# A change to a kernel

A Trainium2 kernel in raw Bass. Each change is traced through the code before it is run; then its result is given, and at the end why.

## The inputs

From the reference program:

~~~python
kernel_name = 'mk_cond_resid_d1_seqx_r4_8c6c49'
_drawn_inputs = setup_inputs
def setup_inputs(seed: int=0):
    np.random.seed(seed)
    _w = jnp.asarray
    def _rec_inputs():
        import jax
        import jax.numpy as jnp
        _rk = jax.random.key(seed)
        x = -0.0002928 + 1 * jax.random.normal(jax.random.fold_in(_rk, 1), (64, 64, 256), jnp.float32)
        _lenS = 64 - jax.random.randint(jax.random.fold_in(_rk, 7), (64,), 0, max(1, 64 // 4) + 1, jnp.int32)
        _lenS2 = 64 - jax.random.randint(jax.random.fold_in(_rk, 8), (64,), 0, max(1, 64 // 4) + 1, jnp.int32)
        cond_256 = -0.106481 + 1.03144 * jax.random.normal(jax.random.fold_in(_rk, 11), (64, 64), jnp.float32)
        return (x, cond_256)
    x, cond_256 = _rec_inputs()
    def _L0_cond_setup():
        import jax, jax.numpy as jnp
        import numpy as np
        TOP_K = 2
        EPS = 1e-06
        B, S, H, G, E, M = (2, 512, 256, 64, 8, 512)
        key = jax.random.key(seed)
        ks = jax.random.split(key, 16)
        s_h = 1.0 / np.sqrt(H)
        s_g = 1.0 / np.sqrt(G)
        s_m = 1.0 / np.sqrt(M)
        return {'x': jax.random.normal(ks[0], (B, S, H), jnp.float32), 'genre_embed': jax.random.normal(ks[1], (B, 1, G), jnp.float32), 'rms_w': jnp.ones((H,), jnp.float32), 'wg_W': jax.random.normal(ks[2], (H, E), jnp.float32) * s_h, 'wg_b': jnp.zeros((E,), jnp.float32), 'gg_W': jax.random.normal(ks[3], (G, E), jnp.float32) * s_g, 'gg_b': jnp.zeros((E,), jnp.float32), 'W1': jax.random.normal(ks[4], (E, H, M), jnp.float32) * s_h, 'b1': jnp.zeros((E, M), jnp.float32), 'W2': jax.random.normal(ks[5], (E, M, M), jnp.float32) * s_m, 'b2': jnp.zeros((E, M), jnp.float32), 'W3': jax.random.normal(ks[6], (E, M, H), jnp.float32) * s_m, 'b3': jnp.zeros((E, H), jnp.float32)}
    _L0_cond_all = _L0_cond_setup()
    _L0_cond_in = {k: v for k, v in _L0_cond_all.items() if k in ('rms_w', 'wg_W', 'wg_b', 'gg_W', 'gg_b', 'W1', 'b1', 'W2', 'b2', 'W3', 'b3')}
    del _L0_cond_all
    return {'x': x, 'cond_256': cond_256, 'L0_cond_rms_w': _L0_cond_in['rms_w'], 'L0_cond_wg_W': _L0_cond_in['wg_W'], 'L0_cond_wg_b': _L0_cond_in['wg_b'], 'L0_cond_gg_W': _L0_cond_in['gg_W'], 'L0_cond_gg_b': _L0_cond_in['gg_b'], 'L0_cond_W1': _L0_cond_in['W1'], 'L0_cond_b1': _L0_cond_in['b1'], 'L0_cond_W2': _L0_cond_in['W2'], 'L0_cond_b2': _L0_cond_in['b2'], 'L0_cond_W3': _L0_cond_in['W3'], 'L0_cond_b3': _L0_cond_in['b3']}
def setup_inputs(seed=0):
    import zlib
    import numpy as np
    out = dict(_drawn_inputs(seed))
    spreads = {'L0_cond_rms_w': (1.0, 0.2),
     'L0_cond_wg_b': (0.0, 0.1),
     'L0_cond_gg_b': (0.0, 0.1),
     'L0_cond_b1': (0.0, 0.32),
     'L0_cond_b2': (0.0, 0.1),
     'L0_cond_b3': (0.0, 0.1)}
    factors = {}
    for name, (base, spread) in spreads.items():
        noise = np.random.default_rng([zlib.crc32(name.encode()), seed]).standard_normal(out[name].shape)
        drawn = base * np.exp(spread * noise) if base else spread * noise
        out[name] = jnp.asarray(drawn.astype(out[name].dtype))
    for name, factor in factors.items():
        out[name] = (out[name] * factor).astype(out[name].dtype)
    return out
~~~

## The kernel

This version passes the check below. Parts that the changes do not touch are left out, as marked.

~~~python
from contextlib import ExitStack
import concourse.bass as bass
from concourse import mybir
ALU = mybir.AluOpType
ACT = mybir.ActivationFunctionType
AX = mybir.AxisListType
RED = bass.bass_isa.ReduceOp
F32 = mybir.dt.float32
F16 = mybir.dt.float16
I32 = mybir.dt.int32
U32 = mybir.dt.uint32
P = 128
E = 8
H = 256
M = 512
N = 4096
J = N // P
G = 64
KH = H // P
KM = M // P
T = 256
SUB = T // P
TILES = (2 * N - E) // T + E
COLS = TILES * SUB
MAXT = N // T
RING = 3
GROUPS = TILES // RING
assert TILES % RING == 0
CHUNK = 2048
CHUNKS = 2 * E
WE = 2 * CHUNK
W1_AT, W3_AT, W2_AT = 0, KH * M, KH * M + KM * H
STAGES = 3
PRM = 12 + H
TOP_LOG = 15
WSCALE = float(2.0 ** 14)
EPS = 1e-6
# ... lines 38 to 61 stand in the diff
QUAD = 4
Q4 = J // 4
def build_moe(nc, x, small_in, cond_in, weights, b3, out):
    with ExitStack() as ctx:
        def sb(name, shape, dt):
            return ctx.enter_context(nc.sbuf_tensor(name, shape, dt))
        def sem(name):
            return ctx.enter_context(nc.semaphore(name))
        w_hi = sb("w_hi", [P, E * WE], F16)
        w_lo = sb("w_lo", [P, E * WE], F16)
        stage = sb("stage", [P, STAGES, CHUNK], F32)
        prm = sb("prm", [P, E, PRM], F32)
        area = sb("area", [P, J * H], F32)
        ident = sb("ident", [P, P], F32)
        tab_from = sb("tab_from", [P, COLS], I32)
# ... lines 77 to 82 stand in the diff
        cprm = sb("cprm", [P, RING, PRM], F32)
        behind = sb("behind", [P, P], F16)
        ones16 = sb("ones16", [P, P], F16)
        iota_r = sb("iota_r", [P, T], F16)
        iota_c = sb("iota_c", [P, TILES], F16)
        packed = sb("packed", [P, KH + KH * E + 2 * E * KM], F32)
        rmsw = packed[:, 0:KH]
        wg_in = packed[:, KH:KH + KH * E].rearrange("p (k e) -> p k e", k=KH)
        bias_in = packed[:, KH + KH * E:].rearrange("p (e c) -> p e c", e=E)
# ... lines 92 to 99 left out
        fsq = sb("fsq", [P, E, 3], F32)
# ... lines 101 to 103 left out
        expo = sb("expo", [P, E, 5], I32)
        scale = sb("scale", [P, E, 5], F32)
        inv_scale = sb("inv_scale", [P, E, 5], F32)
        bound = sb("bound", [P, E, 2], F32)
# ... lines 108 to 111 left out
        rank = sb("rank", [P, E], F32)
        small = sb("small", [P, 7, 16], F32)
        tokv = sb("tokv", [P, J], F32)
        k_tile = sb("k_tile", [P, MAXT], F32)
        i_tile = sb("i_tile", [P, TILES], F32)
        part, whole = small[:, 0, :], small[:, 1, :]
# ... lines 118 to 125 stand in the diff
            return area[:, at[0] - cols:at[0]]
        h1_32, h2_32 = take(KM * T), take(KM * T)
        h1_hi, h1_lo, h2_hi, h2_lo = (take(KM * T // 2).bitcast(F16) for _ in range(4))
        xg = take(RING * SUB * H).rearrange("p (s u h) -> p s u h", s=RING, u=SUB)
        xt_hi, xt_lo = (take(KH * T // 2).bitcast(F16) for _ in range(2))
        y32 = take(SUB * H)
        yb = take(RING * SUB * H).rearrange("p (s u h) -> p s u h", s=RING, u=SUB)
        assert at[0] == J * H
        x_sb = area[:, :].rearrange("p (j h) -> p j h", j=J)
        at[0] = 0
        gate, cand, oh1, oh2, upto = (take(E * J) for _ in range(5))
        second = take(E * J)
        ex = take(E * J + J)
# ... lines 139 to 144 stand in the diff
        slot_f = take(2 * J)
        slot_i = take(2 * J).bitcast(I32)
        part_i = take(2 * J).bitcast(I32)
        wt = take(2 * J)
        wt_h = take(2 * J)
        code, pad, pos_f, wsum = (take(COLS).rearrange("p (u t) -> p u t", u=SUB) for _ in range(4))
        tile16, row_f = take(J).bitcast(F16), take(2 * J)
        pairs = area[:, at[0]:at[0] + 2 * E * J]
        hot_c = take(BATCH * TILES).bitcast(F16).rearrange("p (r n c) -> p r n c", r=2, n=BATCH)
        hot_r = take(BATCH * T).bitcast(F16).rearrange("p (r n c) -> p r n c", r=2, n=BATCH)
        hot_q = take(3 * BATCH * TILES).bitcast(F16).rearrange("p (r n v c) -> p r n v c", r=2, n=BATCH, v=3)
        assert at[0] <= J * H
        def unread(first, n):
            return w_hi[:, first:first + n].bitcast(mybir.dt.bfloat16)
        def chunk_scale(q, a):
            which = 2 if q % 2 else a
            return scale[:, q // 2, which:which + 1]
# ... lines 162 to 171 stand in the diff
            return ap.rearrange("p (e j) -> p j e", e=E)
        def by_half(table):
            return table[:, :].rearrange("p (t u) -> p u t", u=SUB)
        def over_j(ap):
            return ap.unsqueeze(2).to_broadcast([P, E, J])
        def over_e(ap):
            return ap.unsqueeze(1).to_broadcast([P, E, J])
        bank = [ctx.enter_context(nc.psum_tensor(f"bank{b}", [P, 512], F32)) for b in range(8)]
        ps_gate, ps_genre = [bank[6][:, h * P:(h + 1) * P] for h in range(2)], bank[7][:, 0:E]
        ps_sums, ps_whole = bank[7][:, 16:19], bank[7][:, 32:48]
        ps_behind, ps_total = bank[4][:, 0:E * J], bank[4][:, E * J:2 * E * J]
        ps_slots = bank[3][:, 0:3 * COLS].rearrange("p (u c) -> p u c", u=SUB)
        ps_h = [[bank[0], bank[1]], [bank[2], bank[3]]]
        ps_x, ps_y = bank[4], bank[5]
        s_const = sem("s_const")
# ... lines 187 to 193 stand in the diff
        s_xtp = sem("s_xtp")
        s_xts = sem("s_xts")
        s_genre = sem("s_genre")
        s_gmm = sem("s_gmm")
        s_gts = sem("s_gts")
        s_gate = sem("s_gate")
# ... lines 200 to 206 stand in the diff
        s_whole = sem("s_whole")
        s_pool = sem("s_pool")
        s_wsc = sem("s_wsc")
# ... lines 210 to 226 left out
        s_xg = [sem(f"s_xg{s}") for s in range(RING)]
# ... lines 228 to 240 left out
        s_y = sem("s_y")
        s_add = sem("s_add")
# ... lines 243 to 252 stand in the diff
            for c in range(Q4):
                js = J // Q4
                if c == 1:
                    sp.dma_start(packed[:, :], small_in).then_inc(s_small, 16)
# ... lines 257 to 276 stand in the diff
            def link(ins):
                chain[0] += 1
                ins.then_inc(s_pool, 1)
                pool.wait_ge(s_pool, chain[0])
# ... lines 281 to 284 left out
            pool.memset(ones16[:, :], 1.0).then_inc(s_const, 1)
# ... lines 286 to 297 left out
            def power_of_two(to, exponent, square):
                link(pool.tensor_scalar(exponent, square.bitcast(I32), -0.5 * 2.0 ** -MANT, 1.5 * BIAS,
                                        ALU.mult, ALU.add))
                return pool.tensor_scalar(to.bitcast(I32), exponent, float(TOP_LOG), 2.0 ** MANT, ALU.add, ALU.mult)
            def inverse(to, exponent):
                return pool.tensor_scalar(to.bitcast(I32), exponent, -2.0 ** MANT,
                                          (2.0 * BIAS - TOP_LOG) * 2.0 ** MANT, ALU.mult, ALU.add)
            pool.iota(tokv[:, :], pattern=[[1, J]], base=-N // 2, channel_multiplier=J,
                      allow_small_or_imprecise_dtypes=True).then_inc(s_const, 1)
            pool.iota(k_tile[:, :], pattern=[[T, MAXT]], base=0, channel_multiplier=0,
# ... lines 308 to 333 stand in the diff
                pool.wait_ge(s_var, c + 1)
                js = slice(c * J // 4, (c + 1) * J // 4)
# ... lines 336 to 340 left out
            pool.tensor_scalar(xmax4, xmax_all, 4.0, None, ALU.mult)
            link(power_of_two(sx, xexpo, xmax_all))
# ... lines 343 to 349 stand in the diff
                for u in range(SUB):
                    pool.indirect_dma_start(
                        out=xg[:, s, u, :], out_offset=None, in_=x,
                        in_offset=bass.IndirectOffsetOnAxis(ap=rows[:, u:u + 1].bitcast(U32), axis=0),
                    ).then_inc(s_xg[s], 16)
            def copy_parameters(i, s):
                e = pool.value_load(etile[0:1, bass.ds(i, 1)], min_val=0, max_val=E - 1)
                pool.tensor_copy(cprm[:, s, :], prm[:, :, :].rearrange("p e c -> p (e c)")
                                 [:, bass.ds(e * PRM, PRM)]).then_inc(s_prm, 1)
# ... lines 359 to 365 left out
            def step(i, s, first=False, late=None, next2=True, next3=True):
                s2 = (s + 2) % RING
                copy_columns(cto[:, s, :], tab_to, i, s_idx)
                if next3:
                    pool.wait_ge(s_xp, i + 1)
                    copy_columns(cfrom[:, s, :], tab_from, i + 3, s_idx)
                    pool.wait_ge(s_idx, 2 * i + 2)
                    pool.sem_inc(s_own, 1)
                    gather(s, cfrom[:, s, :])
                else:
# ... lines 376 to 382 stand in the diff
                pool.sem_inc(s_own, 1)
                if not first:
                    pool.wait_ge(s_add, i * SUB * 16)
                    pool.sem_inc(s_own, 1)
                if next2:
# ... lines 388 to 394 stand in the diff
                    copy_parameters(i, i)
            pool.wait_ge(s_tab, 1)
            for i in range(2):
                copy_columns(cw[:, i, :], tab_w, i, s_cw)
            pool.wait_ge(s_out0, OUT_PARTS * 16)
            for i in range(PEELED):
                step(i, i % RING, first=(i == 0), late=PARAMETERS_AT.get(i))
# ... lines 402 to 407 left out
            pool.wait_ge(s_add, TILES * SUB * 16)
        @block.scalar
        def _(act):
# ... lines 411 to 417 left out
            def link(ins):
                chain[0] += 1
                ins.then_inc(s_act, 1)
                act.wait_ge(s_act, chain[0])
            def squares(q):
# ... lines 423 to 433 stand in the diff
                    act.activation(junk, staged(q)[:, a * HALF:(a + 1) * HALF], ACT.Square,
                                   accum_out=wsq[:, q // 2, 2 * (q % 2) + a:2 * (q % 2) + a + 1]).then_inc(s_wsq, 1)
            def weight_scales(e):
                act.wait_ge(s_sum, e + 1)
                if e == 0:
                    act.activation(whole, ps_whole, ACT.Copy).then_inc(s_whole, 1)
                act.activation(fsq[:, e, :], ps_sums, ACT.Copy)
                link(act.activation(expo[:, e, 0:3], ps_sums.bitcast(I32), ACT.Identity,
                                    scale=-0.5 * 2.0 ** -MANT, bias=act_bias[:, 0:1]))
                link(act.activation(scale[:, e, 0:3].bitcast(I32), expo[:, e, 0:3], ACT.Identity,
                                    scale=2.0 ** MANT, bias=act_bias[:, 1:2]))
                act.sem_inc(s_wsc, 1)
            def high_parts(q):
                for a in range(2):
                    half = staged(q)[:, a * HALF:(a + 1) * HALF]
                    ins = act.activation(w_hi[:, q * CHUNK + a * HALF:q * CHUNK + (a + 1) * HALF], half, ACT.Copy,
                                         scale=chunk_scale(q, a))
# ... lines 451 to 470 stand in the diff
            def activate(i, slot, layer):
                if layer == 0:
                    act.wait_ge(s_prm, i + 1)
                done, signal, to = ((s_l1, s_h1f, h1_32), (s_l2, s_h2f, h2_32))[layer]
                for b in range(2):
                    act.wait_ge(done, 2 * i + b + 1)
                    for a in range(2):
                        m = 2 * b + a
                        act.activation(to[:, m * T:(m + 1) * T], ps_h[layer][b][:, a * T:(a + 1) * T], ACT.Relu,
                                       bias=cprm[:, slot, 4 + 4 * layer + m:5 + 4 * layer + m],
                                       scale=cprm[:, slot, layer:layer + 1]).then_inc(signal, 1)
            def weigh(i, slot):
                act.wait_ge(s_y32, i + 2)
                act.wait_ge(s_cw, i + 1)
# ... lines 485 to 504 stand in the diff
            act.sem_inc(s_y, 1)
            x_high(0)
# ... lines 507 to 513 stand in the diff
            for s in range(RING):
                i = TILES - RING + s
                step(i, s, next1=i + 1 < TILES, next2=i + 2 < TILES)
        @block.vector
        def _(dve):
            chain = [0]
            def link(ins):
                chain[0] += 1
                ins.then_inc(s_dve, 1)
                dve.wait_ge(s_dve, chain[0])
            def low_parts(q):
                for a in range(2):
                    at_w = q * CHUNK + a * HALF
                    dve.wait_ge(s_whi, 2 * q + a + 1)
                    dve.scalar_tensor_tensor(
# ... lines 529 to 535 stand in the diff
            dve.wait_ge(s_const, 8)
            link(dve.tensor_scalar(tokv[P // 2:P, :], tokv[P // 2:P, :], 1.0, None, ALU.add))
            for k in range(2):
                dve.tensor_copy(values[:, k * J:(k + 1) * J, 0], tokv[:, :])
            def small_inputs():
                dve.wait_ge(s_small, 2 * 16)
                for k in range(KH):
                    for q in range(QUAD):
# ... lines 544 to 550 stand in the diff
                link(dve.tensor_reduce(part.rearrange("p (l e) -> p l e", l=2), bsq, AX.X, ALU.add))
                dve.tensor_scalar(part[:, 0:E], part[:, 0:E], 4.0, None, ALU.mult)
                link(dve.tensor_scalar(part[:, E:], part[:, E:], 2.0, None, ALU.mult))
            def variances(c):
                js = slice(c * J // 4, (c + 1) * J // 4)
                dve.wait_ge(s_ssq, (c + 1) * J // 4)
                dve.tensor_scalar(var[:, js], ssq[:, js], 1.0 / H, EPS, ALU.mult, ALU.add).then_inc(s_var, 1)
# ... lines 558 to 563 left out
            def gates_out(h):
                dve.wait_ge(s_gmm, KH * QUAD * (h + 1))
                dve.tensor_copy(gates_t[:, h, :], bank[4 + h][:, 0:P]).then_inc(s_gts, 1)
            for jq in range(Q4):
                for k in range(KH):
                    u = KH * jq + k
                    dve.wait_ge(s_xtp, u + 1)
                    if u >= XT:
                        dve.wait_ge(s_gmm, u - XT + 1)
                    dve.tensor_copy(xT[:, u % XT, :], bank[u % 4][:, :]).then_inc(s_xts, 1)
# ... lines 574 to 582 left out
                if jq == VARIANCES_AT[-1]:
                    dve.tensor_reduce(xmax, ssq[:, :], AX.X, ALU.max).then_inc(s_norm, 1)
# ... lines 585 to 604 left out
            dve.tensor_tensor(cand_ex[:, 0:E * J].rearrange("p (e j) -> p e j", e=E), ej(gate), over_e(m1),
                              ALU.subtract)
            dve.tensor_tensor(cand_ex[:, E * J:], m2, m1, ALU.subtract).then_inc(s_diff, 1)
            dve.tensor_tensor(sel16, oh1, oh2, ALU.add).then_inc(s_sel, 1)
            dve.wait_ge(s_cnt, 1)
            link(dve.tensor_tensor_scan(upto, restart[:, :], ps_total, 0.0, ALU.mult, ALU.add))
            count = ej(upto)[:, :, J - 1:J]
            link(dve.tensor_tensor(cmp_n.rearrange("p (e k) -> p e k", e=E), count.to_broadcast([P, E, MAXT]),
# ... lines 613 to 623 stand in the diff
            link(dve.tensor_reduce(slot_f.rearrange("p (k j) -> p k j", k=2),
                                   pairs.rearrange("p (k e j) -> p k j e", k=2, e=E), AX.X, ALU.add))
            link(dve.tensor_copy(slot_i, slot_f))
            dve.tensor_scalar(part_i, slot_i, T - 1, None, ALU.bitwise_and)
            link(dve.tensor_scalar(slot_i, slot_i, T.bit_length() - 1, None, ALU.logical_shift_right))
# ... lines 629 to 638 left out
            for b in range(2 * J // BATCH):
# ... lines 640 to 642 left out
                for n in range(BATCH):
                    at_n = b * BATCH + n
                    dve.tensor_scalar(hot_r[:, b % 2, n, :], iota_r[:, :], row_f[:, at_n:at_n + 1], None, ALU.is_equal)
                link(dve.tensor_tensor(hot_c[:, b % 2], iota_c[:, :].unsqueeze(1).to_broadcast([P, BATCH, TILES]),
                                       tile16[:, ns].unsqueeze(2).to_broadcast([P, BATCH, TILES]), ALU.is_equal))
                ins = dve.tensor_tensor(hot_q[:, b % 2],
                                        hot_c[:, b % 2].unsqueeze(2).to_broadcast([P, BATCH, 3, TILES]),
                                        values[:, ns, :].unsqueeze(3).to_broadcast([P, BATCH, 3, TILES]), ALU.mult)
# ... lines 651 to 657 stand in the diff
            inv = ps_slots.rearrange("p u (v t) -> p u v t", v=3)
            link(dve.tensor_scalar(pos_f, inv[:, :, 0, :], 0.0, None, ALU.is_gt))
            link(dve.scalar_tensor_tensor(code, inv[:, :, 0, :], float(N // 2), pos_f, ALU.add, ALU.subtract))
            link(dve.tensor_copy(by_half(tab_from), code))
            dve.sem_inc(s_from, 1)
            for q in range(2):
                low_parts(q)
            def tables():
# ... lines 666 to 669 left out
                dve.tensor_scalar(by_half(tab_w), wsum, 1.0 / WSCALE, None, ALU.mult).then_inc(s_tab, 1)
            def x_low(i):
                dve.wait_ge(s_xhi, i + 1)
                dve.scalar_tensor_tensor(xt_lo, ps_x[:, :], sx, xt_hi, ALU.mult, ALU.subtract).then_inc(s_xs, 1)
            def split(i, layer):
                full, half_done, signal = ((s_h1f, s_h1h, s_h1), (s_h2f, s_h2h, s_h2))[layer]
                h, hi, lo = ((h1_32, h1_hi, h1_lo), (h2_32, h2_hi, h2_lo))[layer]
                for b in range(2):
                    cols = slice(b * 2 * T, (b + 1) * 2 * T)
                    dve.wait_ge(full, 4 * i + 2 * b + 2)
                    dve.tensor_copy(hi[:, cols], h[:, cols]).then_inc(half_done, 1)
                    dve.wait_ge(half_done, 2 * i + b + 1)
                    dve.tensor_tensor(lo[:, cols], h[:, cols], hi[:, cols], ALU.subtract).then_inc(signal, 1)
            def finish(i, slot):
                dve.wait_ge(s_l3, i + 1)
                dve.wait_ge(s_y, 2 * i + 1)
                dve.scalar_tensor_tensor(
# ... lines 687 to 713 stand in the diff
            for s in range(RING):
                i = TILES - RING + s
# ... lines 716 to 724 stand in the diff
                    u = KH * jq + k
                    if u >= 4:
                        pe.wait_ge(s_xts, u - 3)
                    for d in range(4):
                        ins = nc.tensor.transpose(bank[u % 4][:, d * P:(d + 1) * P],
                                                  x_sb[:, 4 * jq + d, k * P:(k + 1) * P], ident[:, :])
                    ins.then_inc(s_xtp, 1)
            def gates(jq):
                q = jq % QUAD
                for k in range(KH):
# ... lines 735 to 741 left out
                    ins.then_inc(s_gmm, 1)
# ... lines 743 to 745 left out
            def weight_sums(e):
                pe.wait_ge(s_wsq, 4 * (e + 1))
                if e == 0:
                    pe.wait_ge(s_norm, 1)
                    nc.tensor.matmul(ps_whole, ones32[:, :], part, start=True, stop=True)
                else:
                    pe.wait_ge(s_wsc, e)
                nc.tensor.matmul(ps_sums, ones32[:, :], wsq[:, e, 0:3], start=True, stop=False)
# ... lines 754 to 760 stand in the diff
            nc.tensor.matmul(ps_genre, cond_s, ggw_s, start=True, stop=True).then_inc(s_genre, 1)
            for jq in range(1, Q4):
                transposes(jq)
                gates(jq - 1)
                if jq == QUAD + 1:
# ... lines 766 to 777 stand in the diff
                    for u in range(SUB):
                        ins = nc.tensor.matmul(ps_slots[:, u, :], hot_r[:, b % 2, n, u * P:(u + 1) * P],
                                               hot_q[:, b % 2, n].rearrange("p v c -> p (v c)"),
# ... lines 781 to 788 stand in the diff
                    pe.wait_ge(s_xs, i)
                for k in range(KH):
                    for u in range(SUB):
                        ins = nc.tensor.transpose(ps_x[:, k * T + u * P:k * T + (u + 1) * P],
# ... lines 793 to 796 left out
            def layer(w, first, chunks, parts, banks, signal):
                hi, lo = parts
                for m in range(KM):
                    for k in range(chunks):
                        at_w = first + k * M + m * P
                        cols = slice(k * T, (k + 1) * T)
                        for n, (wp, xp) in enumerate(((w_hi, hi), (w_hi, lo), (w_lo, hi))):
                            ins = nc.tensor.matmul(
                                banks[m // 2][:, (m % 2) * T:(m % 2 + 1) * T], wp[:, bass.ds(w + at_w, P)],
                                xp[:, cols], start=(k == 0 and n == 0), stop=(k == chunks - 1 and n == 2))
                    if m % 2:
# ... lines 808 to 814 stand in the diff
                pe.wait_ge(s_h1, 2 * i + 2)
                layer(w, W2_AT, KM, (h1_hi, h1_lo), ps_h[1], s_l2)
            def layer3(i, w):
                pe.wait_ge(s_h2, 2 * i + 2)
                pe.wait_ge(s_y32, i + 1)
                for u in range(SUB):
                    for k in range(KM):
# ... lines 822 to 828 left out
            def step(i, s, turn, sums=None, next1=True, next2=True):
                w = weights_at(i)
                layer2(i, w)
                if sums is not None:
                    weight_sums(sums)
                if next1:
                    layer1(i + 1, weights_at(i + 1))
# ... lines 836 to 843 stand in the diff
            for i in range(PEELED):
                step(i, i % RING, i // RING, sums=SUMS_AT.get(i))
            wait_lows(pe, CHUNKS - 1)
            with pe.Fori(PEELED // RING, GROUPS - 1, 1) as g:
                for s in range(RING):
                    step(g * RING + s, s, g)
            for s in range(RING):
                i = TILES - RING + s
                step(i, s, GROUPS - 1, next1=i + 1 < TILES, next2=i + 2 < TILES)
def kernel(x, cond_256, L0_cond_rms_w, L0_cond_wg_W, L0_cond_wg_b, L0_cond_gg_W, L0_cond_gg_b,
# ... lines 854 to 866 left out
    packed = np.concatenate([
# ... lines 868 to 884 left out
~~~

## The check

Each version is built for the chip and then run in the instruction-level simulator with its race detector on. The run must end, and the outputs must be finite and agree with the reference within bounds. A version can fail by a data race, a semaphore race, a deadlock, NaN or inf, wrong values, a read of memory that it has not written, or a refusal by the build. The simulator fills memory that was never written with NaN and refuses most reads of bytes that still belong to an earlier tile. The race detector takes semaphore waits and drains, with what follows from them, as order. Queue order serves between TensorE's matmuls and transposes, except in the row-tile case below; on another engine it does not order a compute instruction's write after an earlier compute instruction's read, whatever the distance. It also counts as data races, when nothing orders them, two engines on one PSUM bank and 32-partition quadrant, reads included; two matmuls from different row tiles of one tiling mode into one bank and quadrant; and two Pool instructions in which different Q7 cores both read or both write the same 16 partitions, the cores being counted from each operand's start partition. A wait on an engine's compute instruction covers its earlier compute instructions. Most reads of SBUF or PSUM bytes last written under another tensor's name are refused, padding included.

## Change 1, to the kernel above

~~~diff
--- before.py
+++ after.py
@@ -38,24 +38,27 @@
 FAR = 1 << 20
 BATCH = 8
 HALF = CHUNK // 2
-PEELED = 3 * RING
-EARLY = 5
-SQUARED = 12
-GUEST = {3: ("lo", 2), 4: ("lo", 3), 5: ("lo", 4), 6: ("lo", 5), 7: ("hi", 5), 8: ("lo", 6), 9: ("hi", 6),
-         10: ("lo", 7), 11: ("hi", 7)}
-RINGED = {0: (0, 1, None), 1: (1, 1, None), 2: (2, 1, None), 12: (0, 2, 0), 13: (1, 2, 1), 14: (2, 2, 2),
-          15: (0, 3, 12)}
-BEHIND = {5: 7, 6: 9, 7: 11}
-LOWS_AT = {0: (4, 5), 1: (6, 7), 2: (8, 9), 3: (10, 11, 12), 4: (13,), 5: (14, 15)}
-SQUARES_AT = {0: (12, 13), 1: (14,), 4: (15,)}
-HIGHS_AT = {2: 5, 3: 6, 5: 7}
-SUMS_AT = {2: 6, 5: 7}
-PARAMETERS_AT = {1: 5, 4: 6, 5: 7}
-assert max(LOWS_AT) < PEELED and sorted(GUEST | RINGED) == list(range(CHUNKS))
-assert all(2 * e + 1 in sum((LOWS_AT[i] for i in LOWS_AT if i <= e - 2), ()) for e in range(2, E))
-SUMS_AFTER_BATCH = {1: 2, 4: 3, 7: 4}
+PEELED = 7 * RING
+T_FIRST = 2 * N // T // E
+FRONT = 2
+PACE = 3
+PLACES = 6
+PLACE = [0 if q == CHUNKS - 1 else q % PLACES for q in range(CHUNKS)]
+BEFORE = [max([p for p in range(q) if PLACE[p] == PLACE[q]], default=None) for q in range(CHUNKS)]
+LOWS_AT, SQUARES_AT, SUMS_AT, HIGHS_AT, PARAMETERS_AT = {0: 2, 1: 3}, {}, {}, {}, {}
+for rank in range(FRONT, E):
+    begin = PACE * (rank - FRONT)
+    SQUARES_AT.update({begin: 2 * rank, begin + 1: 2 * rank + 1})
+    SUMS_AT[begin + 2] = rank
+    HIGHS_AT.update({begin + 2: 2 * rank, begin + 3: 2 * rank + 1})
+    LOWS_AT.update({begin + 3: 2 * rank, begin + 4: 2 * rank + 1})
+    PARAMETERS_AT[begin + 3] = rank
+    assert begin + 4 <= T_FIRST * rank - 2
+assert max(LOWS_AT) < PEELED
+SUMS_BEHIND_BATCH = 4
 OUT_PARTS = 8
 WARM_START = 24
+WARM_TILES = 56
 BIAS, MANT = 127, 23
 VARIANCES_AT = (1, 2, 3, 4)
 XT = 4
@@ -77,6 +80,7 @@
         tab_to = sb("tab_to", [P, COLS], I32)
         tab_w = sb("tab_w", [P, COLS], F32)
         etile = sb("etile", [P, TILES], I32)
+        order = sb("order", [P, E], I32)
         cfrom = sb("cfrom", [P, RING, SUB], I32)
         cto = sb("cto", [P, RING, SUB], I32)
         cw = sb("cw", [P, RING, SUB], F32)
@@ -118,8 +122,8 @@
         xmax, xmax_all = small[:, 2, 0:1], small[:, 3, 0:1]
         xmax4, xexpo = small[:, 3, 1:2], small[:, 4, 2:3].bitcast(I32)
         sx, inv_sx = small[:, 4, 0:1], small[:, 4, 1:2]
-        ntile, tend = small[:, 5, 0:E], small[:, 5, E:2 * E]
-        ones8, genre = small[:, 6, 0:E], small[:, 6, E:2 * E]
+        ntile, first_slot = small[:, 5, 0:E], small[:, 5, E:2 * E]
+        tile_end, genre = small[:, 6, 0:E], small[:, 6, E:2 * E]
         at = [0]
         def take(cols):
             at[0] += cols
@@ -139,6 +143,8 @@
         sel16 = take(E * J // 2).bitcast(F16)
         cmp_n = take(E * MAXT)
         cmp_t = take(TILES * E)
+        above, at_rank, weighed = (take(E * E).rearrange("p (a b) -> p a b", a=E) for _ in range(3))
+        key, rank_of, order_f = (take(E) for _ in range(3))
         et_f = take(TILES)
         cand_ex = take(E * J + J)
         m1, m2, r1, rs = (take(J) for _ in range(4))
@@ -162,10 +168,11 @@
         xT = w_hi[:, E * WE - XT * 4 * 2 * P:].bitcast(F32).rearrange("p (r c) -> p r c", r=XT)
         gates_t = w_lo[:, 0:4 * P].bitcast(F32).rearrange("p (h c) -> p h c", h=2)
         def staged(q):
-            if q in GUEST:
-                part, e = GUEST[q]
-                return (w_hi if part == "hi" else w_lo)[:, e * WE:(e + 1) * WE].bitcast(F32)
-            return stage[:, RINGED[q][0], :]
+            place = PLACE[q]
+            if place < STAGES:
+                return stage[:, place, :]
+            part, e = ((w_lo, 7), (w_hi, 7), (w_lo, 6))[place - STAGES]
+            return part[:, e * WE:(e + 1) * WE].bitcast(F32)
         def ej(ap):
             return ap.rearrange("p (e j) -> p e j", e=E)
         def je(ap):
@@ -187,7 +194,7 @@
         s_cid = sem("s_cid")
         s_small = sem("s_small")
         s_x = [sem(f"s_x{c}") for c in range(Q4)]
-        s_w = [sem(f"s_w{c}") for c in range(STAGES)]
+        s_w = [sem(f"s_w{c}") for c in range(PLACES)]
         s_out0 = sem("s_out0")
         s_b3 = sem("s_b3")
         s_wgs = sem("s_wgs")
@@ -200,7 +207,7 @@
         s_ssq = sem("s_ssq")
         s_var = sem("s_var")
         s_pow = sem("s_pow")
-        s_guest = [sem(f"s_guest{q}") for q in GUEST]
+        s_order = sem("s_order")
         s_wsq = sem("s_wsq")
         s_sum = sem("s_sum")
         s_act = sem("s_act")
@@ -243,10 +250,7 @@
         def wait_lows(engine, q):
             engine.wait_ge(s_low, 2 * (q + 1))
         def wait_staged(engine, q):
-            if q in GUEST:
-                engine.wait_ge(s_guest[q - STAGES], 16)
-            else:
-                engine.wait_ge(s_w[RINGED[q][0]], 16 * RINGED[q][1])
+            engine.wait_ge(s_w[PLACE[q]], 16 * PLACE[:q + 1].count(PLACE[q]))
         block = ctx.enter_context(nc.Block())
         @block.sync
         def _(sp):
@@ -257,20 +261,20 @@
                 sp.dma_start(area[:, c * js * H:(c + 1) * js * H],
                              x.rearrange("(p j) h -> p (j h)", p=P)[:, c * js * H:(c + 1) * js * H])\
                   .then_inc(s_x[c], 16)
-            for q in range(CHUNKS):
-                if q in GUEST:
-                    if q == 11:
-                        sp.wait_ge(s_gmm, KH * Q4)
-                    sp.dma_start(staged(q), weights[q]).then_inc(s_guest[q - STAGES], 16)
-                else:
-                    if RINGED[q][2] is not None:
-                        wait_lows(sp, RINGED[q][2])
-                    sp.dma_start(staged(q), weights[q]).then_inc(s_w[RINGED[q][0]], 16)
-                if q == SQUARED - 1:
-                    sp.dma_start(prm[:, :, 12:PRM], b3.unsqueeze(0).to_broadcast([P, E, H])).then_inc(s_b3, 16)
-                    for n in range(OUT_PARTS):
-                        rows = slice(n * N // OUT_PARTS, (n + 1) * N // OUT_PARTS)
-                        sp.dma_start(out[rows, :], x[rows, :]).then_inc(s_out0, 16)
+            for n in range(OUT_PARTS):
+                rows = slice(n * N // OUT_PARTS, (n + 1) * N // OUT_PARTS)
+                sp.dma_start(out[rows, :], x[rows, :]).then_inc(s_out0, 16)
+            sp.wait_ge(s_order, 1)
+            for e in range(E):
+                label = sp.value_load(order[0:1, e:e + 1], min_val=0, max_val=E - 1)
+                for q in (2 * e, 2 * e + 1):
+                    if q == PLACES:
+                        sp.wait_ge(s_xg[1], SUB * 16)
+                    if BEFORE[q] is not None:
+                        wait_lows(sp, BEFORE[q])
+                    sp.dma_start(staged(q), weights[bass.ds(label * 2 + q % 2, 1), :, :].rearrange("c p f -> (c p) f"))\
+                      .then_inc(s_w[PLACE[q]], 16)
+                sp.dma_start(prm[:, e, 12:PRM], b3[bass.ds(label, 1), :].to_broadcast([P, H])).then_inc(s_b3, 16)
         @block.gpsimd
         def _(pool):
             chain = [0]
@@ -308,26 +312,28 @@
                       allow_small_or_imprecise_dtypes=True).then_inc(s_const, 1)
             pool.iota(i_tile[:, :], pattern=[[1, TILES]], base=0, channel_multiplier=0,
                       allow_small_or_imprecise_dtypes=True).then_inc(s_const, 1)
-            def parameters(first, n):
-                es = slice(first, first + n)
-                one, two = bound[:, es, 0], bound[:, es, 1]
-                w1_sq, w2_sq = fsq[:, es, 0], fsq[:, es, 2]
-                pool.wait_ge(s_wsc, first + n)
+            def parameters(e):
+                label = pool.value_load(order[0:1, e:e + 1], min_val=0, max_val=E - 1)
+                one, two = bound[:, e, 0:1], bound[:, e, 1:2]
+                w1_sq, w2_sq = fsq[:, e, 0:1], fsq[:, e, 2:3]
+                pool.wait_ge(s_wsc, e + 1)
+                pool.wait_ge(s_b3, 16 * (e + 1))
                 link(pool.tensor_scalar(one, w1_sq, xmax4, None, ALU.mult))
-                link(pool.tensor_tensor(one, one, whole[:, es], ALU.add))
+                link(pool.tensor_tensor(one, one, whole[:, bass.ds(label, 1)], ALU.add))
                 link(pool.tensor_tensor(two, one, w2_sq, ALU.mult))
-                link(pool.tensor_tensor(two, two, whole[:, E + first:E + first + n], ALU.add))
-                link(power_of_two(scale[:, es, 3:5], expo[:, es, 3:5], bound[:, es, :]))
-                link(inverse(inv_scale[:, es, :], expo[:, es, :]))
-                c1, c2, c3 = (prm[:, es, c] for c in range(3))
-                s1, s3, s2, sh1, sh2 = (scale[:, es, c] for c in range(5))
-                inv_s1, inv_s3, inv_s2, inv_sh1, inv_sh2 = (inv_scale[:, es, c] for c in range(5))
+                link(pool.tensor_tensor(two, two, whole[:, bass.ds(label + E, 1)], ALU.add))
+                link(power_of_two(scale[:, e, 3:5], expo[:, e, 3:5], bound[:, e, :]))
+                link(inverse(inv_scale[:, e, :], expo[:, e, :]))
+                c1, c2, c3 = (prm[:, e, c:c + 1] for c in range(3))
+                s1, s3, s2, sh1, sh2 = (scale[:, e, c:c + 1] for c in range(5))
+                inv_s1, inv_s3, inv_s2, inv_sh1, inv_sh2 = (inv_scale[:, e, c:c + 1] for c in range(5))
                 pool.tensor_scalar(c1, sh1, inv_sx, None, ALU.mult)
                 pool.tensor_tensor(c2, sh2, inv_sh1, ALU.mult)
                 pool.tensor_tensor(c3, inv_sh2, inv_s3, ALU.mult)
-                for at, sh in ((4, sh1), (8, sh2)):
-                    bias = prm[:, es, at:at + 4]
-                    link(pool.tensor_tensor(bias, bias, sh.unsqueeze(2).to_broadcast([P, n, 4]), ALU.mult))
+                for at, sh in ((0, sh1), (KM, sh2)):
+                    link(pool.tensor_scalar(prm[:, e, 4 + at:4 + at + KM],
+                                            packed[:, bass.ds(label * (2 * KM) + (KH + KH * E + at), KM)],
+                                            sh, None, ALU.mult))
                 pool.tensor_tensor(c1, c1, inv_s1, ALU.mult)
                 return pool.tensor_tensor(c2, c2, inv_s2, ALU.mult)
             def inverse_rms(c):
@@ -343,7 +349,9 @@
             link(inverse(inv_sx, xexpo))
             pool.memset(prm[:, :, 3:4], 0.0).then_inc(s_sx, 1)
             pool.wait_ge(s_whole, 1)
-            link(parameters(0, EARLY))
+            pool.wait_ge(s_order, 1)
+            for e in range(FRONT):
+                link(parameters(e))
             def copy_columns(to, table, i, signal):
                 pool.tensor_copy(to, table[:, bass.ds(i * SUB, SUB)]).then_inc(signal, 1)
             def gather(s, rows):
@@ -376,7 +384,7 @@
                     last = TILES - RING
                     pool.wait_ge(s_idx, 2 * last + (i - last) + 1)
                 if late is not None:
-                    link(parameters(late, 1))
+                    link(parameters(late))
                 if next2:
                     copy_parameters(i + 2, s2)
                 pool.wait_ge(s_y, 2 * i + 3)
@@ -388,7 +396,6 @@
                     copy_columns(cw[:, s2, :], tab_w, i + 2, s_cw)
                 add_rows(i, s)
             pool.wait_ge(s_from, 1)
-            pool.wait_ge(s_b3, 16)
             for i in range(RING):
                 gather(i, tab_from[:, i * SUB:(i + 1) * SUB])
                 if i < 2:
@@ -423,11 +430,8 @@
                 wait_staged(act, q)
                 for a in range(2):
                     n = 2 * q + a
-                    if q < 2 * EARLY:
+                    if q < 2 * FRONT:
                         junk = unread(n * HALF, HALF)
-                    elif q < SQUARED:
-                        act.wait_ge(s_wsq, n - 3)
-                        junk = unread((n - 4) * HALF, HALF)
                     else:
                         act.wait_ge(s_wsq, n)
                         junk = unread_late[:, :]
@@ -451,20 +455,14 @@
                     ins.then_inc(s_whi, 1)
             act.wait_ge(s_const, 8)
             act.wait_ge(s_ssq, J)
-            for q in range(4):
-                squares(q)
             act.wait_ge(s_diff, 1)
             act.activation(ex, cand_ex, ACT.Exp).then_inc(s_exp, 1)
-            for e in range(EARLY):
+            for q in range(2 * FRONT):
+                squares(q)
+            for e in range(FRONT):
                 weight_scales(e)
-                if e == EARLY - 1:
-                    act.wait_ge(s_wsq, 2 * SQUARED)
                 high_parts(2 * e)
                 high_parts(2 * e + 1)
-                if 2 * e + 4 < SQUARED:
-                    squares(2 * e + 4)
-                    squares(2 * e + 5)
-            weight_scales(EARLY)
             def x_high(i):
                 act.wait_ge(s_xp, i + 1)
                 act.activation(xt_hi, ps_x[:, :], ACT.Copy, scale=sx).then_inc(s_xhi, 1)
@@ -485,20 +483,20 @@
                 for u in range(SUB):
                     act.activation(yb[:, slot, u, :], y32[:, u * H:(u + 1) * H], ACT.Copy,
                                    scale=cw[:, slot, u:u + 1]).then_inc(s_y, 1)
-            def step(i, s, squared=(), late=None, next1=True, next2=True):
+            def step(i, s, squared=None, high=None, next1=True, next2=True):
                 activate(i, s, 1)
                 if next1:
                     activate(i + 1, (s + 1) % RING, 0)
                 if next2:
                     x_high(i + 2)
-                for q in squared:
-                    squares(q)
-                if late is not None:
-                    if late > EARLY:
-                        weight_scales(late)
-                    wait_lows(act, BEHIND[late])
-                    high_parts(2 * late)
-                    high_parts(2 * late + 1)
+                if high is not None:
+                    if high % 2 == 0:
+                        weight_scales(high // 2)
+                    if high // 2 == E - 1:
+                        wait_lows(act, 10)
+                    high_parts(high)
+                if squared is not None:
+                    squares(squared)
                 weigh(i, s)
             act.wait_ge(s_from, 1)
             act.wait_ge(s_sx, 1)
@@ -507,7 +505,7 @@
             activate(0, 0, 0)
             x_high(1)
             for i in range(PEELED):
-                step(i, i % RING, squared=SQUARES_AT.get(i, ()), late=HIGHS_AT.get(i))
+                step(i, i % RING, squared=SQUARES_AT.get(i), high=HIGHS_AT.get(i))
             with act.Fori(PEELED // RING, GROUPS - 1, 1) as g:
                 for s in range(RING):
                     step(g * RING + s, s)
@@ -529,7 +527,6 @@
                         w_lo[:, at_w:at_w + HALF], staged(q)[:, a * HALF:(a + 1) * HALF],
                         chunk_scale(q, a), w_hi[:, at_w:at_w + HALF], ALU.mult, ALU.subtract)\
                         .then_inc(s_low, 1)
-            dve.memset(ones8, 1.0)
             link(dve.memset(wgs[:, :, :, :], 0.0))
             link(dve.memset(restart[:, :], 1.0))
             link(dve.memset(ej(restart[:, :])[:, :, 0:1], 0.0))
@@ -544,7 +541,6 @@
                         ins = dve.tensor_scalar(wgs[:, k, q, q * E:(q + 1) * E], wg_in[:, k, :], rmsw[:, k:k + 1],
                                                 None, ALU.mult)
                 ins.then_inc(s_wgs, 1)
-                dve.tensor_copy(prm[:, :, 4:12], bias_in)
                 bsq = bias_sq[:, 0:64].rearrange("p (l e c) -> p l e c", l=2, e=E)
                 link(dve.tensor_tensor(bsq, bias_in.rearrange("p e (l c) -> p l e c", l=2),
                                        bias_in.rearrange("p e (l c) -> p l e c", l=2), ALU.mult))
@@ -613,11 +609,21 @@
                                    k_tile[:, :].unsqueeze(1).to_broadcast([P, E, MAXT]), ALU.is_gt))
             link(dve.tensor_reduce(ntile, cmp_n.rearrange("p (e k) -> p e k", e=E), AX.X, ALU.add))
             link(dve.tensor_scalar(ntile, ntile, 1.0, None, ALU.max))
-            link(dve.tensor_tensor_scan(tend, ones8, ntile, 0.0, ALU.mult, ALU.add))
-            link(dve.tensor_tensor(ntile, tend, ntile, ALU.subtract))
-            link(dve.tensor_scalar(ntile, ntile, float(T), None, ALU.mult))
+            link(dve.scalar_tensor_tensor(key, ntile, float(E), rank[:, :], ALU.mult, ALU.add))
+            link(dve.tensor_tensor(above, key.unsqueeze(1).to_broadcast([P, E, E]),
+                                   key.unsqueeze(2).to_broadcast([P, E, E]), ALU.is_gt))
+            dve.tensor_tensor(weighed, above, ntile.unsqueeze(1).to_broadcast([P, E, E]), ALU.mult)
+            link(dve.tensor_reduce(rank_of, above, AX.X, ALU.add))
+            dve.tensor_tensor(at_rank, rank_of.unsqueeze(1).to_broadcast([P, E, E]),
+                              i_tile[:, 0:E].unsqueeze(2).to_broadcast([P, E, E]), ALU.is_equal)
+            link(dve.tensor_reduce(first_slot, weighed, AX.X, ALU.add))
+            link(dve.tensor_tensor(at_rank, at_rank, i_tile[:, 0:E].unsqueeze(1).to_broadcast([P, E, E]), ALU.mult))
+            dve.tensor_tensor(tile_end, first_slot, ntile, ALU.add)
+            link(dve.tensor_reduce(order_f, at_rank, AX.X, ALU.add))
+            dve.tensor_copy(order[:, :], order_f).then_inc(s_order, 1)
+            link(dve.tensor_scalar(first_slot, first_slot, float(T), None, ALU.mult))
             link(dve.tensor_tensor(upto, upto, ps_behind, ALU.add))
-            link(dve.tensor_tensor(ej(upto), ej(upto), over_j(ntile), ALU.add))
+            link(dve.tensor_tensor(ej(upto), ej(upto), over_j(first_slot), ALU.add))
             both = area[:, 2 * E * J:4 * E * J].rearrange("p (k c) -> p k c", k=2)
             link(dve.tensor_tensor(pairs.rearrange("p (k c) -> p k c", k=2), both,
                                    upto.unsqueeze(1).to_broadcast([P, 2, E * J]), ALU.mult))
@@ -651,7 +657,7 @@
                 ins.then_inc(s_hot, 1)
             link(dve.tensor_tensor(cmp_t.rearrange("p (i e) -> p i e", e=E),
                                    i_tile[:, :].unsqueeze(2).to_broadcast([P, TILES, E]),
-                                   tend.unsqueeze(1).to_broadcast([P, TILES, E]), ALU.is_ge))
+                                   tile_end.unsqueeze(1).to_broadcast([P, TILES, E]), ALU.is_ge))
             link(dve.tensor_reduce(et_f, cmp_t.rearrange("p (i e) -> p i e", e=E), AX.X, ALU.add))
             link(dve.tensor_scalar(etile[:, :], et_f, float(E - 1), None, ALU.min))
             dve.wait_ge(s_inv, 2 * J // BATCH)
@@ -687,27 +693,23 @@
                     y32.rearrange("p (u h) -> p u h", u=SUB), ps_y[:, :].rearrange("p (u h) -> p u h", u=SUB),
                     cprm[:, slot, 2:3], cprm[:, slot, 12:PRM].unsqueeze(1).to_broadcast([P, SUB, H]),
                     ALU.mult, ALU.add).then_inc(s_y32, 1)
-            def step(i, s, late=(), next1=True, next2=True):
+            def step(i, s, late=None, next1=True, next2=True):
                 split(i, 1)
                 if next1:
                     split(i + 1, 0)
                 if next2:
                     x_low(i + 2)
-                for q in late[:1]:
-                    low_parts(q)
+                if late is not None:
+                    low_parts(late)
                 finish(i, s)
-                for q in late[1:]:
-                    low_parts(q)
             dve.wait_ge(s_sx, 1)
             dve.sem_inc(s_y32, 1)
             x_low(0)
             tables()
-            low_parts(2)
             split(0, 0)
             x_low(1)
-            low_parts(3)
             for i in range(PEELED):
-                step(i, i % RING, late=LOWS_AT.get(i, ()))
+                step(i, i % RING, late=LOWS_AT.get(i))
             with dve.Fori(PEELED // RING, GROUPS - 1, 1) as g:
                 for s in range(RING):
                     step(g * RING + s, s)
@@ -716,9 +718,9 @@
                 step(i, s, next1=i + 1 < TILES, next2=i + 2 < TILES)
         @block.tensor
         def _(pe):
-            def keep_busy(n, operand):
+            def keep_busy(n, operand, unused):
                 for _ in range(n):
-                    nc.tensor.matmul(bank[7][:, 0:operand.shape[-1]], operand[:, 0:P], operand, start=True, stop=True)
+                    nc.tensor.matmul(unused[:, 0:operand.shape[-1]], operand[:, 0:P], operand, start=True, stop=True)
             def transposes(jq):
                 pe.wait_ge(s_x[jq], 16)
                 for k in range(KH):
@@ -754,7 +756,7 @@
                 nc.tensor.matmul(ps_sums[:, 2:3], ones32[:, :], wsq[:, e, 3:4], start=False, stop=True)\
                   .then_inc(s_sum, 1)
             pe.wait_ge(s_const, 1)
-            keep_busy(WARM_START, ones16[:, :])
+            keep_busy(WARM_START, ones16[:, :], bank[7])
             pe.wait_ge(s_cid, 1)
             transposes(0)
             pe.wait_ge(s_wgs, 1)
@@ -766,12 +768,10 @@
                     gates_back(0)
             gates(Q4 - 1)
             gates_back(1).then_inc(s_gate, 1)
-            weight_sums(0)
             pe.wait_ge(s_const, 8)
             pe.wait_ge(s_sel, 1)
             nc.tensor.matmul(ps_behind, behind[:, :], sel16, start=True, stop=True)
             nc.tensor.matmul(ps_total, ones16[:, :], sel16, start=True, stop=True).then_inc(s_cnt, 1)
-            weight_sums(1)
             for b in range(2 * J // BATCH):
                 pe.wait_ge(s_hot, b + 1)
                 for n in range(BATCH):
@@ -781,8 +781,9 @@
                                                start=(b == 0 and n == 0 and u == 0),
                                                stop=(b == 2 * J // BATCH - 1 and n == BATCH - 1 and u == SUB - 1))
                 ins.then_inc(s_inv, 1)
-                if b in SUMS_AFTER_BATCH:
-                    weight_sums(SUMS_AFTER_BATCH[b])
+                if b == SUMS_BEHIND_BATCH:
+                    for e in range(FRONT):
+                        weight_sums(e)
             def transpose_x(i, slot, turn):
                 pe.wait_ge(s_xg[slot], turn * SUB * 16)
                 if not (isinstance(i, int) and i == 0):
@@ -808,7 +809,7 @@
                         ins.then_inc(signal, 1)
             def layer1(i, w):
                 if isinstance(i, int):
-                    wait_lows(pe, 2 * min(i, E - 1) + 1)
+                    wait_lows(pe, 2 * min(i // T_FIRST, E - 1) + 1)
                 pe.wait_ge(s_xs, i + 1)
                 layer(w, W1_AT, KH, (xt_hi, xt_lo), ps_h[0], s_l1)
             def layer2(i, w):
@@ -836,8 +837,8 @@
                 if next2:
                     transpose_x(i + 2, (s + 2) % RING, turn + (s + 2) // RING + 1)
                 layer3(i, w)
-            weight_sums(5)
             pe.wait_ge(s_from, 1)
+            keep_busy(WARM_TILES, ones16[:, :], bank[6])
             transpose_x(0, 0, 1)
             layer1(0, weights_at(0))
             transpose_x(1, 1, 1)
~~~

### Trace

1. Hunks in order.
 - Constants: PEELED 21, T_FIRST, PLACE/BEFORE, and step maps built from them.
 - New SBUF `order` [P,8] I32. `small` renames `tend` to `first_slot` and replaces `ones8` with `tile_end`.
 - The `area` scratch gains `above`, `at_rank`, `weighed`, `key`, `rank_of`, `order_f`.
 - `staged` goes by PLACE. `s_w` has 6 entries, `s_guest` goes, `s_order` comes.
 - SP: `out` is seeded first, then a wait on `s_order`, then weights and b3 per expert by `label`; `s_b3` gets eight DMAs.
 - Pool: `parameters(e)` per rank, with a wait on `s_b3` for each.
 - ACT: `squares` after `exp`, with new steps for the high parts.
 - DVE: ranking of the experts, and one `low_parts` per step.
 - PE: `weight_sums` 0 and 1 behind batch 4, and `keep_busy` into `bank[6]`.

2. Constants. TILES = 8184//256 + 8 = 39, COLS 78, GROUPS 13, T_FIRST 4. Rank 2 has squares at steps 0 and 1, sums at 2, highs at 2 and 3, lows at 3 and 4. Rank 7 has squares at 15 and 16, sums at 17, highs at 17 and 18, lows at 18 and 19, all under 21. Tile counts sum to at least 32 and are sorted descending, so rank r starts at tile 4r or later. `layer1(8)`, issued in step 7, waits for q=5, whose low part is in step 4. Rank 1 has q=2 and 3 in steps 0 and 1, before `layer1(4)` in step 3. The loop follows `wait_lows(pe, CHUNKS - 1)`. The schedule covers use.

3. Scratch space in columns: 1824 through `ex`, 1952 `sel16`, 2080 `cmp_n`, 2392 `cmp_t`, +216 new = 2608, 2647, 2935, 3063, then 3383, 3695, 3791, `hot_c` to 4103, `hot_r` to 6151, `hot_q` to 7087. The limit is 8192. `both` at 512:1024 is still `oh1`, `oh2`. `wsum` now lies at 3617:3695, in `h2_lo`, which only DVE `split` writes, after `tables()`. `hot_r` and `hot_q` overlap `xg`, `xt_hi` and `yb`, all written only behind `s_from`, itself behind `s_inv` at its last value. This closes.

4. Is the ranking right? `above[a,b] = key[b] > key[a]`; `rank_of[a]` sums over b; `first_slot[a]` sums the tile counts of larger keys. `at_rank[a,b] = (rank_of[b] == a)` times b, summed, gives the label at rank a. Keys are distinct if `rank` holds eight distinct values spanning less than 8; its writing lines are left out. `weighed` is unlinked but precedes the linked `rank_of` reduce. The first `at_rank` precedes the linked `first_slot` reduce, and `tile_end` precedes the linked `order_f` reduce. Only then is `first_slot` scaled. `etile` counts ends passed, hence the rank. Correct.

5. Do staging places collide? q=3 and 9 use `w_lo` of 7; q=4 and 10 `w_hi` of 7; q=5 and 11 `w_lo` of 6; q=6,7,8, 12,13,14 and 15 use `stage`. Reloads wait for lows: q=10 for 4, q=11 for 5, q=15 for 12. `xT` shares `w_hi` of 7, but its readers finish before `s_gate`, from which routing and `s_order` follow. `high_parts(14)` overwrites q=10 behind `wait_lows(act, 10)`.

6. Does `low_parts(12)` in DVE step 15 overwrite `w_lo` of 6 while `low_parts(11)` in step 13 may still read it? Queue order does not serve. ACT `weigh(13)` waits `s_y32` ≥ 15, that is `finish(13)`, which stands after `low_parts(11)`. ACT then issues `high_parts(12)` in step 14, and DVE waits for its `s_whi`. Ordered.

7. The `s_w` counts: place 0 carries q=0, 6, 12, 15 with waits 16, 32, 48, 64. Each later DMA follows a wait on low parts, which themselves followed the earlier completion. Only one is in flight per semaphore, so each count has one meaning.

8. PSUM. `weight_sums(1)` waits `s_wsc` ≥ 1, so ACT has left bank 7. `keep_busy` into bank 6 follows `s_from`, behind DVE's gate reads; the exact gate-reading lines are left out. The 128-column operand is legal.

9. Deadlock? SP at q=6 waits `s_xg[1]` ≥ 32. That gather follows `parameters(0)` and `(1)`, which need b3 for e=0 and 1 and ACT on q=0..3, all issued earlier. PE stops behind batch 4 for squares that need only `s_order`, raised before any batch. `weight_sums(2)` in PE step 2 needs `s_wsq` 12, given by ACT steps 0 and 1. No cycle.

10. `s_b3`. The old code had one DMA and one `pool.wait_ge(s_b3, 16)`. Now SP runs `sp.dma_start(prm[:, e, 12:PRM], b3[...]...).then_inc(s_b3, 16)` for each e, while Pool runs `pool.wait_ge(s_b3, 16 * (e + 1))`: 16 for e=0, 32 for e=1, 48 for e=2. Does SP wait for one before it issues the next? For e=0, 1, 2 the chunks are q=0..5, whose BEFORE is None and none of which equals PLACES. So SP has no wait at all between the three b3 DMAs, and three can be in flight on `s_b3`.

11. Can another increment meet the wait? The Trainium skill's page DMA: Bandwidth & Descriptors says completion is not FIFO per issuing engine, and that two DMAs in flight sharing one semaphore can fill each other's count before the first has landed. So `s_b3` ≥ 32 can be met by increments of e=2 in place of those of e=1. The `s_order` and `s_wsc` waits do not close it for e=1: ACT's `wait_staged` watches `s_w` of q=0..3, all issued before the b3 copy of e=1. Two other accumulating DMA waits take the full issued count: `s_out0` waits OUT_PARTS * 16, and `s_add` at step i waits for all i*SUB issued.

12. `copy_parameters(0, 0)` reads `prm[..., 12:]` behind the count of `parameters(0)`. The semaphore ambiguity is met first, at Pool's first `parameters(0)`, and holds on every schedule, as nothing orders the increments.

13. Remaining new operands: `packed[:, bass.ds(...)]` and `whole[:, bass.ds(label, 1)]` are SBUF reads on Pool, with sources finished behind `s_order` and `s_whole`. The slices are in range: the last bias start is 7*8+18+4 = 78, plus 4, against a width of 82.

14. Weighing: arithmetic, places, space and progress hold. The open fault is the shared `s_b3` with intermediate waits while up to three of its DMAs are in flight. The forecast is a semaphore race; the main doubt is whether the detector orders DMAs of one queue.

Verdict before the run: it fails with a semaphore race (chance of passing: 17 in 100).

### Result

The version failed with a semaphore race.

~~~text
SemaphoreRace: Pool (I-425) waits for semaphore $118 s_b3 >= 32, which can be met by SP (I-125) (incremented it to 32) and also by SP (I-153) (incremented it to 48): on hardware the wait may pass after either.
~~~

## Trying a fix

Steps 10 and 11 found it: Pool I-425's `s_b3` >= 32 belongs to `parameters(1)`, SP's I-125 to rank 1's b3 copy, I-153 to rank 2's. Waiting on SP for earlier copies keeps one in flight, curing every rank without seven extra semaphores.

~~~diff
--- before.py
+++ after.py
@@ -275,4 +275,6 @@
                     sp.dma_start(staged(q), weights[bass.ds(label * 2 + q % 2, 1), :, :].rearrange("c p f -> (c p) f"))\
                       .then_inc(s_w[PLACE[q]], 16)
+                if e:
+                    sp.wait_ge(s_b3, 16 * e)
                 sp.dma_start(prm[:, e, 12:PRM], b3[bass.ds(label, 1), :].to_broadcast([P, H])).then_inc(s_b3, 16)
         @block.gpsimd
~~~

Each b3 copy after the first is now issued only behind all earlier increments of `s_b3`, so a count of 16 * (e + 1) has one meaning. The new SP wait depends only on copies already issued and cannot close a cycle. The `s_w` reloads already wait for low parts. The remaining risk is a fault that this race hid, in the new staging places or the ranking, whose inputs are partly left out. Chance of passing: 77 in 100.

The patched version passed the check.

The pass confirms that ordering the b3 copies closes the reported race; it covers ranking, staging and schedule only as one whole, and the patched version was not run on a chip. The patch cures the fault, but it gives up the overlap among b3 copies, and SP's in-order stream holds later weight loads behind those waits.

## Why change 1 failed

The deciding rule is on the Trainium skill's DMA page: completion is not FIFO per issuing engine, so where nothing orders the copies, a count below the full issued total names no particular transfer. Before the change a single b3 DMA, with one wait for its full count, protected these lines.

The trace in hindsight. The trace's forecast was right. Steps 10 and 11 decided it: no SP wait between the first three b3 copies, and intermediate counts that other copies can fill.

As a forecast of the report, step 12 is false where it says the ambiguity "is met first, at Pool's first `parameters(0)`". The message names the wait of `parameters(1)`. The wait of `parameters(0)` was not the one reported.

Step 4 leans on left-out lines for `rank`, as it says.

The result settles step 14's doubt for this pair: the detector does not take one SP queue as ordering the increments of I-125 and I-153. No data race on `prm` was reported; in the patched version SP's waits give Pool's counts one meaning, and so cover the read in step 12.

To carry over. When one DMA becomes several on a shared semaphore with intermediate waits, and nothing else orders the waiting engine after the increments that a wait counts, check each increment that the wait does not count: it must be ordered after that wait, or after the increments that the wait counts. A wait on the issuing engine before the next issue is one way to give that order. If an uncounted increment is ordered after neither, the count names no particular transfer.
